# Delta-rule attention with short convolution plus routed expert feed-forward

A Trainium2 kernel in raw Bass, and a series of changes to it. Each change is traced through the code, then its result is given.

A first loop of `NG` = 4 trips normalises the tokens two groups of 512 at a time: vector computes statistics, gpsimd the reciprocal roots, the tensor engine transposes and gate logits, and scalar the second normalised copy. After a routing step, a loop of `B` = 8 trips runs one batch of attention per trip and interleaves `U` = 5 expert tiles with it. The tensor engine fills PSUM banks in the order of `FILLS`, rotating over `NB` = 5 banks, and scalar and vector copy the results out. Expert rows are gathered and scattered by gpsimd DMAs, and a last loop adds them to `res` for sync to store. Order between engines comes from semaphores; `Signal.at(b, n)` gives the threshold for event n of trip b.

## The inputs

The reference program's inputs, by name, type and shape:

~~~text
L0_attn_x: float32 [8, 512, 256]
L0_attn_Wq: float32 [256, 256]
L0_attn_Wk: float32 [256, 256]
L0_attn_Wv: float32 [256, 256]
L0_attn_Wb: float32 [256, 4]
L0_attn_conv_q: float32 [256, 1, 4]
L0_attn_conv_k: float32 [256, 1, 4]
L0_attn_conv_v: float32 [256, 1, 4]
L0_attn_g: float32 [64]
L0_attn_Wo: float32 [256, 256]
L0_ffn_centroids: float32 [8, 256]
L0_ffn_ln_g: float32 [8, 256]
L0_ffn_ln_b: float32 [8, 256]
L0_ffn_w1: float32 [8, 256, 1024]
L0_ffn_b1: float32 [8, 1024]
L0_ffn_w2: float32 [8, 1024, 256]
L0_ffn_b2: float32 [8, 256]
~~~

## The kernel

This version passes the check below. Parts that the changes do not touch are left out, as marked.

~~~python
from contextlib import ExitStack
import numpy as np
import concourse.bass as bass
from concourse import mybir
F32 = mybir.dt.float32
I32 = mybir.dt.int32
ALU = mybir.AluOpType
ACT = mybir.ActivationFunctionType
AX_X = mybir.AxisListType.X
P = 128
B, L, D = 8, 512, 256
NH, HD = 4, 64
CH = 64
E, F = 8, 1024
KS = 4
EPS = 1e-5
T = L // P
NT = B * T
KH = D // P
FC = F // P
NCH = L // CH
TILES = 5 * B
U = TILES // B
LV = [2, 4, 8, 16, 32]
NL = len(LV)
GC = E + NH
CONST = {}
# ... lines 28 to 34 left out
NCONST = _at
# ... lines 36 to 60 left out
FILLS = [(f"proj{p}", "conv", 3 * (p + 1)) for p in range(6)]
# ... lines 62 to 73 left out
FILL_AT = {n: j for j, (n, _, _) in enumerate(FILLS)}
NB = 5
class Signal:
    def __init__(self, sem, per):
        self.sem, self.per = sem, per
    def at(self, b, n):
        return b * self.per + n
def build_program(nc, x, wqkv, wo, gate, convw, g2, lnp, w1, b12, w2, consts, out):
    with ExitStack() as ctx:
        def sb(name, shape, dt=F32):
            return ctx.enter_context(nc.sbuf_tensor(name, shape, dt))
        def sem(name):
            return ctx.enter_context(nc.semaphore(name))
        xn2_dram = nc.dram_tensor("xn2_scratch", [B * L, D], F32).ap()
        xT_dram = nc.dram_tensor("xT_scratch", [B, P, KH * L], F32).ap()
        ffn_dram = nc.dram_tensor("ffn_scratch", [B * L, D], F32).ap()
# ... lines 90 to 96 left out
        CW = sb("CW", [P, 6, KS])
        GW = sb("GW", [P, KH, GC])
        cst = sb("cst", [P, NCONST])
        C = {n: cst[:, at:at + w] for n, (at, w) in CONST.items()}
# ... lines 101 to 114 left out
        k_tok = sb("k_tok", [P, T, D])
        kvb = sb("kvb", [P, T, 2 * D])
        WU = sb("WU", [P, T, 2 * D])
        KW = sb("KW", [P, T, 2 * D])
        sq = [KW[:, 0:2].rearrange("p t (a d) -> p (t a) d", a=2), KW[:, 2:4].rearrange("p t (a d) -> p (t a) d", a=2)]
        ss = sb("ss", [P, 2, T * NH])
        rn = sb("rn", [P, 2, T * NH])
        qk_dot = sb("qk_dot", [P, T])
        tril = sb("tril", [P, 1])
        bet = sb("bet", [P, T, NH])
        Ai = sb("Ai", [P, 2, T])
        negL = sb("negL", [P, T, P])
        negLT = sb("negLT", [P, T, P])
        level = sb("level", [P, 2, T, P])
        M = sb("M", [P, T, P])
        N = sb("N", [P, T, P])
        Y = sb("Y", [P, T, P])
        decay = sb("decay", [P, 2, KH, NCH])
        Sd = sb("Sd", [P, KH, NCH])
# ... lines 134 to 165 left out
        LNP = sb("LNP", [E, 4 * P])
        bank = [ctx.enter_context(nc.psum_tensor(f"bank{i}", [P, 512], F32)) for i in range(8)]
# ... lines 168 to 173 left out
        STEPS = 10
# ... lines 175 to 195 left out
        S = {n: Signal(sem(n), per) for n, per in dict(
# ... lines 197 to 211 left out
        CONST_LOADS = 7
        NG = B // 2
        def ffn_at(b, u, name, n):
            per = ffn[name].per // U
            return b * ffn[name].per + u * per + n
        block = ctx.enter_context(nc.Block())
        @block.sync
        def _(sp):
            xg_v = x.rearrange("(g t p) d -> g p t d", t=T, p=P)
            xn2_v = xn2_dram.rearrange("(g t p) d -> g p t d", t=T, p=P)
            sp.dma_start(res[:, 0:T, :], xg_v[0]).then_inc(x_in[0], 16)
            sp.dma_start(res[:, T:2 * T, :], xg_v[1]).then_inc(x_in[1], 16)
            def store_group(i, r):
                g = 2 * i + r
                sp.wait_ge(xn2_ready.sem, xn2_ready.at(i, r + 1))
                sp.dma_start(xn2_v[bass.ds(g, 1)].rearrange("g p t d -> (g p) t d"), xn2[r]).then_inc(xn2_out[r], 16)
                sp.wait_ge(xTs_act.sem, xTs_act.at(i, r + 1))
                sp.wait_ge(xTs_dve.sem, xTs_dve.at(i, r + 1))
                sp.dma_start(xT_dram[bass.ds(g, 1)].rearrange("g p l -> (g p) l"),
                             xTs[r].rearrange("p a l -> p (a l)")).then_inc(xT_out[r], 16)
            with sp.Fori(0, NG - 1) as i:
                for r in range(2):
                    g = 2 * i + r + 2
                    sp.wait_ge(x_in[r], 16 * (i + 1))
                    sp.dma_start(res[:, bass.ds(g * T, T), :],
                                 xg_v[bass.ds(g, 1)].rearrange("g p t d -> (g p) t d")).then_inc(x_in[r], 16)
                    store_group(i, r)
            for r in range(2):
                store_group(NG - 1, r)
            def load_expert(e):
                s = e % 2
                if e:
                    sp.wait_ge(w_in, 48 * e)
                sp.dma_start(W1[:, s], w1[e].rearrange("(k p) f -> p k f", p=P)).then_inc(w_in, 16)
                sp.dma_start(W2[:, s], w2[e].rearrange("(c p) d -> p c d", p=P)).then_inc(w_in, 16)
                sp.dma_start(B12[:, s], b12[e:e + 1, :].to_broadcast([P, F + D])).then_inc(w_in, 16)
            load_expert(0)
            load_expert(1)
            sp.wait_ge(tables, 3)
            for e in range(2, E):
                sp.wait_ge(ffn["ys"].sem, sp.value_load(end_of[0:1, e - 2:e - 1], min_val=0, max_val=TILES))
                load_expert(e)
            for u in range(U):
                sp.wait_ge(scattered[u], 16 * B)
            y_v = ffn_dram.rearrange("(g t p) d -> g p t d", t=T, p=P)
            out_v = out.rearrange("(g t p) d -> g p t d", t=T, p=P)
            sp.wait_ge(S["res"].sem, 2 * B)
            for r in range(2):
                sp.dma_start(y_back[r][:], y_v[r]).then_inc(y_in[r], 16)
            def store_sum(i, r):
                sp.wait_ge(sum_ready.sem, sum_ready.at(i, r + 1))
                sp.dma_start(out_v[bass.ds(2 * i + r, 1)].rearrange("g p t d -> (g p) t d"),
                             res[:, bass.ds((2 * i + r) * T, T), :]).then_inc(out_done[r], 16)
            with sp.Fori(0, NG - 1) as i:
                for r in range(2):
                    store_sum(i, r)
                    sp.dma_start(y_back[r][:], y_v[bass.ds(2 * i + r + 2, 1)].rearrange("g p t d -> (g p) t d")).then_inc(y_in[r], 16)
            for r in range(2):
                store_sum(NG - 1, r)
            for r in range(2):
                sp.wait_ge(out_done[r], 16 * NG)
        @block.gpsimd
        def _(pool):
            pool.memset(neg_half[:], -0.5).then_inc(half_ready, 1)
            pool.memset(xg[:], 0.0).then_inc(xg_clear, 1)
            pool.wait_ge(half_ready, 1)
            def rsqrt(dst, src):
                return pool.tensor_tensor(dst, src, neg_half[:, 0:src.shape[1]], ALU.pow)
            with pool.Fori(0, NG) as i:
                for r in range(2):
                    g = 2 * i + r
                    for n, (src, dst) in enumerate(((1, 0), (2, 3))):
                        pool.wait_ge(var_ready.sem, var_ready.at(i, 2 * r + n + 1))
                        if n:
                            pool.wait_ge(xn2_ready.sem, xn2_ready.at(i, 0))
                        rsqrt(rstd[:, r, dst], rstd[:, r, src]).then_inc(rsqrt_ready.sem, 1)
                    pool.wait_ge(xn_ready.sem, xn_ready.at(i, r + 1))
                    here = res[:, bass.ds(g * T, T), :]
                    pool.tensor_tensor(here, here, xn[r][:], ALU.add).then_inc(base_ready.sem, 1)
            for r in range(2):
                pool.wait_ge(xn2_out[r], 16 * NG)
            pool.wait_ge(tables, 3)
            pool.wait_ge(xg_clear, 1)
            def plain_wait(s, value):
                value = pool.snap(value)
                pool.wait_ge(half_ready, 1)
                pool.wait_ge(s, value)
            def gather(b, u):
                pool.indirect_dma_start(xg[:, u, :], None, xn2_dram,
                                        bass.IndirectOffsetOnAxis(ap=idg[:, u:u + 1], axis=0),
                                        bounds_check=B * L - 1, oob_is_err=False).then_inc(gathered[u], 16)
            def scatter(b, u):
                plain_wait(ffn["ys"].sem, ffn_at(b, u, "ys", 1))
                pool.indirect_dma_start(ffn_dram, bass.IndirectOffsetOnAxis(ap=idsc[:, u:u + 1], axis=0),
                                        ys[:, u, :], None,
                                        bounds_check=B * L - 1, oob_is_err=False).then_inc(scattered[u], 16)
            def level_mask(b, l):
                if l == 0:
                    pool.wait_ge(S["negLT"].sem, S["negLT"].at(b, 1))
                if l >= 2:
                    pool.wait_ge(fill.sem, fill.at(b, FILL_AT[f"Y{l - 2}"] + 1))
                pool.tensor_tensor(level[:, l % 2], negLT[:],
                                   C[f"level{LV[l]}_T"].unsqueeze(1).to_broadcast([P, T, P]),
                                   ALU.mult).then_inc(S["levelT"].sem, 1)
            with pool.Fori(0, B) as b:
                plain_wait(ffn["xt"].sem, b * U)
                pool.tensor_copy(idg[:], ids[:, bass.ds(b * U, U)]).then_inc(idg_ready.sem, 1)
                plain_wait(idg_ready.sem, idg_ready.at(b, 1))
                for u in range(U):
                    gather(b, u)
                for u in range(U):
                    plain_wait(scattered[u], 16 * b)
                pool.tensor_copy(idsc[:], ids[:, bass.ds(b * U, U)]).then_inc(ids_ready.sem, 1)
                pool.wait_ge(ids_ready.sem, ids_ready.at(b, 1))
                scatter(b, 0)
                pool.wait_ge(S["sumsq"].sem, S["sumsq"].at(b, 2))
                rsqrt(rn[:].rearrange("p c h -> p (c h)"), ss[:].rearrange("p c h -> p (c h)")).then_inc(S["rn"].sem, 1)
                scatter(b, 1)
                level_mask(b, 0)
                level_mask(b, 1)
                scatter(b, 2)
# ... lines 333 to 336 left out
                scatter(b, 4)
                pool.wait_ge(S["rms"].sem, S["rms"].at(b, 1))
                rsqrt(rms[:, 2], rms[:, 1]).then_inc(S["rrms"].sem, 1)
        @block.scalar
        def _(act):
            for dst, src in [(cst[:], consts), (GW[:], gate.rearrange("(k p) c -> p k c", p=P)),
                             (Wqkv[:], wqkv.rearrange("(k p) c -> p k c", p=P)),
                             (Wo[:], wo.rearrange("(k p) c -> p k c", p=P)), (G2[:], g2),
                             (CW[:], convw.rearrange("(c p) k -> p c k", p=P)), (LNP[:], lnp)]:
                act.dma_start(dst, src).then_inc(const_in, 16)
            act.wait_ge(const_in, 16 * CONST_LOADS)
            with act.Fori(0, NG) as i:
                for r in range(2):
                    act.wait_ge(xn_ready.sem, xn_ready.at(i, r + 1))
                    act.wait_ge(rsqrt_ready.sem, rsqrt_ready.at(i, 2 * r + 2))
                    act.wait_ge(xn2_out[r], 16 * i)
                    for t in range(T):
                        last = act.activation(xn2[r][:, t], xn[r][:, t], ACT.Copy, scale=rstd[:, r, 3, t:t + 1])
                    last.then_inc(xn2_ready.sem, 1)
                    act.wait_ge(xT_filled.sem, xT_filled.at(i, 2 * r + 1))
                    act.wait_ge(xT_out[r], 16 * i)
                    act.activation(xTs[r][:, 0], bank[2 * r][:], ACT.Copy).then_inc(xTs_act.sem, 1)
            act.wait_ge(route, 1)
            act.activation(alpha[:], r_amax, ACT.Sigmoid).then_inc(sigm, 1)
            act.activation(beta[:], logits[:, :, E:], ACT.Sigmoid).then_inc(sigm, 1)
            act.activation(Wo[:], Wo[:], ACT.Copy, scale=G2[:]).then_inc(wo_ready, 1)
            for r in range(2):
                act.wait_ge(xT_out[r], 16 * NG)
            act.wait_ge(r_pe, 6)
            act.wait_ge(tables, 3)
            def xln_part(b, u):
                t = b * U + u
                act.wait_ge(ffn["xt"].sem, ffn_at(b, u, "xt", 1))
                for k in range(KH):
                    act.activation(xln[:, k], F2[:, k * P:(k + 1) * P], ACT.Identity,
                                   scale=lnT[:, k, bass.ds(t, 1)],
                                   bias=lnT[:, 2 + k, bass.ds(t, 1)]).then_inc(ffn["xln"].sem, 1)
            def relu_part(b, u):
                act.wait_ge(ffn["ht"].sem, ffn_at(b, u, "ht", 1))
                act.activation(hT[:, 0:4], F2[:].rearrange("p (c q) -> p c q", q=P), ACT.Relu).then_inc(ffn["hT"].sem, 1)
                act.wait_ge(ffn["ht"].sem, ffn_at(b, u, "ht", 2))
                act.activation(hT[:, 4:8], F0[:].rearrange("p (c q) -> p c q", q=P), ACT.Relu).then_inc(ffn["hT"].sem, 1)
            with act.Fori(0, B) as b:
                def filled(name):
                    act.wait_ge(fill.sem, fill.at(b, FILL_AT[name] + 1))
                def src(name):
                    return bank[FILL_AT[name] % NB][:]
                def wait(name, n):
                    act.wait_ge(S[name].sem, S[name].at(b, n))
                act.wait_ge(S["res"].sem, S["res"].at(b, 0))
                act.dma_start(xT[:].rearrange("p a l -> p (a l)"),
                              xT_dram[bass.ds(b, 1)].rearrange("g p l -> (g p) l")).then_inc(xT_in.sem, 16)
                def scale_tap(p):
                    filled(f"proj{p}")
                    if p >= 2:
                        wait("silu", p - 1)
                    act.activation(y[:, p % 2], src(f"proj{p}"), ACT.Copy, scale=CW[:, p, KS - 1:KS]).then_inc(S["scaled"].sem, 1)
                def silu(p):
                    wait("conv", 3 * (p + 1))
                    act.activation(qkvT[:, p], y[:, p % 2], ACT.Silu).then_inc(S["silu"].sem, 1)
                scale_tap(0)
                scale_tap(1)
                xln_part(b, 0)
                silu(0)
                scale_tap(2)
                silu(1)
                scale_tap(3)
                silu(2)
# ... lines 405 to 420 left out
                for n, (name, dst) in enumerate((("knT0", knT[:, 0]), ("knT1", knT[:, 1]),
                                                 ("kbT0", kbT[:, 0]), ("kbT1", kbT[:, 1]))):
                    filled(name)
                    act.activation(dst, src(name), ACT.Copy).then_inc(S["kT"].sem, 1)
                xln_part(b, 2)
                filled("LT")
                act.activation(negLT[:].rearrange("p t q -> p (t q)"), src("LT"), ACT.Copy).then_inc(S["negLT"].sem, 1)
                relu_part(b, 2)
                for l in range(NL):
# ... lines 430 to 433 left out
                    filled(f"Y{l}")
                    act.activation(Y[:].rearrange("p t q -> p (t q)"), src(f"Y{l}"), ACT.Copy).then_inc(S["lvlY"].sem, 1)
                xln_part(b, 4)
                for t in range(T):
                    filled(f"WU{t}")
                    act.activation(WU[:, t], src(f"WU{t}"), ACT.Copy).then_inc(S["WU"].sem, 1)
                relu_part(b, 4)
                wait("o", T)
                act.activation(sq[0], o[:], ACT.Square).then_inc(S["osq"].sem, 1)
                for h in range(KH):
                    filled(f"oT{h}")
                    act.activation(oT[:, h], src(f"oT{h}"), ACT.Copy).then_inc(S["oT"].sem, 1)
        @block.tensor
        def _(pe):
            pe.wait_ge(const_in, 16 * CONST_LOADS)
            with pe.Fori(0, NG) as i:
                for r in range(2):
                    pe.wait_ge(xn_ready.sem, xn_ready.at(i, r + 1))
                    pe.wait_ge(xTs_act.sem, xTs_act.at(i, r) - 1 if r else xTs_act.at(i, 0))
                    pe.wait_ge(xTs_dve.sem, xTs_dve.at(i, r) - 1 if r else xTs_dve.at(i, 0))
                    for k in range(KH):
                        for t in range(T):
                            last = pe.transpose(bank[2 * r + k][:, t * P:(t + 1) * P], xn[r][:, t, k * P:(k + 1) * P], ident)
                        last.then_inc(xT_filled.sem, 1)
                    pe.wait_ge(xTs_act.sem, xTs_act.at(i, r + 1))
                    pe.wait_ge(xTs_dve.sem, xTs_dve.at(i, r + 1))
                    pe.wait_ge(logits_ready.sem, logits_ready.at(i, r))
                    for t in range(T):
                        for k in range(KH):
                            last = pe.matmul(bank[4][:, t * GC:(t + 1) * GC], xTs[r][:, k, t * P:(t + 1) * P], GW[:, k],
                                             start=k == 0, stop=k == KH - 1)
                    last.then_inc(gate_filled.sem, 1)
            pe.wait_ge(route, 4)
            hot = r_hot.rearrange("p t e -> p (t e)")
            pe.matmul(bank[0][:, 0:NT * E], C["before"], hot, start=True, stop=True).then_inc(r_pe, 1)
            pe.matmul(bank[1][:, 0:NT * E], C["ones"], hot, start=True, stop=True).then_inc(r_pe, 1)
            pe.wait_ge(hothi_ready, 1)
            for n in range(NT):
                if n % 8 == 0:
                    pe.wait_ge(hotlo_ready, n // 8 + 1)
                last = pe.matmul(bank[2][:, 0:TILES], r_hotlo[:, n % 8], r_hothi[:, n], start=n == 0, stop=n == NT - 1)
                if n % 8 == 7:
                    last.then_inc(hotlo_used, 1)
            pe.wait_ge(tables, 2)
            for n in range(4):
                pe.matmul(bank[3][:, n * TILES:(n + 1) * TILES], LNP[:, n * P:(n + 1) * P], r_oht[0:E, :],
                          start=True, stop=True).then_inc(r_pe, 1)
            pe.wait_ge(tables, 3)
            pe.wait_ge(wo_ready, 1)
            pe.wait_ge(sd_clear, 1)
            def ffn_x(b, u):
                pe.wait_ge(gathered[u], 16 * (b + 1))
                for k in range(KH):
                    last = pe.transpose(F2[:, k * P:(k + 1) * P], xg[:, u, k * P:(k + 1) * P], ident)
                last.then_inc(ffn["xt"].sem, 1)
            def ffn_up(b, u):
                t = b * U + u
                slot = pe.value_load(slot_of[0:1, bass.ds(t, 1)], min_val=0, max_val=1)
                need = pe.value_load(need_of[0:1, bass.ds(t, 1)], min_val=48, max_val=48 * E)
                pe.wait_ge(w_in, need)
                pe.wait_ge(ffn["xln"].sem, ffn_at(b, u, "xln", 2))
                pe.wait_ge(ffn["ys"].sem, t)
                for n, dst in enumerate((F0, F1)):
                    for k in range(KH):
                        last = pe.matmul(dst[:], xln[:, k], W1[:, bass.ds(slot, 1), k, n * 512:(n + 1) * 512].rearrange("p s f -> p (s f)"),
                                         start=k == 0, stop=k == KH - 1)
                    last.then_inc(ffn["h"].sem, 1)
                return slot
            def ffn_turn(b, u):
                for n, dst in enumerate((F2, F0)):
                    pe.wait_ge(ffn["hs"].sem, ffn_at(b, u, "hs", n + 1))
                    for c in range(4):
                        last = pe.transpose(dst[:, c * P:(c + 1) * P], hs[:, (4 * n + c) * P:(4 * n + c + 1) * P], ident)
                    last.then_inc(ffn["ht"].sem, 1)
            def ffn_down(b, u, slot):
                pe.wait_ge(ffn["hT"].sem, ffn_at(b, u, "hT", 1))
                for c in range(FC):
                    if c == 4:
                        pe.wait_ge(ffn["hT"].sem, ffn_at(b, u, "hT", 2))
                    last = pe.matmul(F1[:, 0:D], hT[:, c], W2[:, bass.ds(slot, 1), c, :].rearrange("p s d -> p (s d)"),
                                     start=c == 0, stop=c == FC - 1)
                last.then_inc(ffn["y"].sem, 1)
            with pe.Fori(0, B) as b:
                reached = {}
                def wait(name, n):
                    if reached.get(name, 0) < n:
                        reached[name] = n
                        pe.wait_ge(S[name].sem, S[name].at(b, n))
                def into(name):
                    j = FILL_AT[name]
                    if j >= NB:
                        _, reader, n = FILLS[j - NB]
                        wait(reader, n)
                    return bank[j % NB]
                def done(last):
                    last.then_inc(fill.sem, 1)
                def proj(p):
                    dst = into(f"proj{p}")
                    for k in range(KH):
                        last = pe.matmul(dst[:], Wqkv[:, k, p * P:(p + 1) * P], xT[:, k], start=k == 0, stop=k == KH - 1)
                    done(last)
                def to_tokens(c, kind, n):
                    dst = into(kind + ("01", "23")[n])
                    wait("silu", 2 * c + 2)
                    for t in range(2):
                        for k in range(KH):
                            last = pe.transpose(dst[:, t * D + k * P:t * D + (k + 1) * P],
                                                qkvT[:, 2 * c + k, (2 * n + t) * P:(2 * n + t + 1) * P], ident)
                    done(last)
                def turn_half(name, src):
                    dst = into(name)
                    for t in range(T):
                        last = pe.transpose(dst[:, t * P:(t + 1) * P], src(t), ident)
                    done(last)
                def four(name, lhsT, rhs):
                    dst = into(name)
                    for t in range(T):
                        last = pe.matmul(dst[:, t * P:(t + 1) * P], lhsT(t), rhs(t), start=True, stop=True)
                    done(last)
                def join(l):
                    wait("levelT", l + 1)
                    wait("lvlM", l + 1)
                    four(f"Y{l}", lambda t: level[:, l % 2, t], lambda t: M[:, t])
                def joined(l):
                    wait("lvlY", l + 1)
                    wait("lvlN", l + 1)
                    if l < NL - 1:
                        four(f"M{l}", lambda t: N[:, t], lambda t: Y[:, t])
                    four(f"N{l}", lambda t: Y[:, t], lambda t: N[:, t])
                pe.wait_ge(S["res"].sem, S["res"].at(b, 0))
                ffn_x(b, 0)
                pe.wait_ge(xT_in.sem, xT_in.at(b, 16))
# ... lines 566 to 655 left out
        def _(dve):
            dve.memset(Sd[:], 0.0).then_inc(sd_clear, 1)
            with dve.Fori(0, NG) as i:
                for r in range(2):
                    g = 2 * i + r
                    n = [STEPS * r]
                    def step(ins):
                        n[0] += 1
                        ins.then_inc(stat.sem, 1)
                    def stepped():
                        dve.wait_ge(stat.sem, stat.at(i, n[0]))
                    dve.wait_ge(x_in[r], 16 * (i + 1))
                    dve.wait_ge(xn2_ready.sem, xn2_ready.at(i, 0))
                    for t in range(T):
                        step(dve.bn_stats(stats[:, r, t], res[:, bass.ds(g * T + t, 1), :].rearrange("p t d -> p (t d)")))
                    at = dve.snap(stat.at(i, n[0]))
                    dve.wait_ge(sd_clear, 1)
                    dve.wait_ge(stat.sem, at)
                    for t in range(T):
                        last = dve.bn_aggr(mv[:, r, t], stats[:, r, t])
                    step(last)
                    stepped()
                    var, rs, sv = mv[:, r, :, 1], rstd[:, r, 0], rstd[:, r, 4]
                    dve.tensor_single_scalar(rstd[:, r, 1], var, EPS, ALU.add).then_inc(var_ready.sem, 1)
                    dve.wait_ge(base_ready.sem, base_ready.at(i, 0))
                    dve.wait_ge(gate_filled.sem, gate_filled.at(i, 0))
                    dve.wait_ge(rsqrt_ready.sem, rsqrt_ready.at(i, 2 * r + 1))
                    for t in range(T):
                        last = dve.tensor_scalar(xn[r][:, t], res[:, bass.ds(g * T + t, 1), :].rearrange("p t d -> p (t d)"),
                                                 mv[:, r, t, 0:1], rs[:, t:t + 1], ALU.subtract, ALU.mult)
                        if t < 3:
                            step(last)
                    last.then_inc(xn_ready.sem, 1)
                    step(dve.tensor_tensor(sv, rs, rs, ALU.mult))
                    stepped()
                    step(dve.tensor_tensor(sv, sv, var, ALU.mult))
                    stepped()
                    dve.tensor_single_scalar(rstd[:, r, 2], sv, EPS, ALU.add).then_inc(var_ready.sem, 1)
                    assert n[0] == STEPS * (r + 1), n
                    dve.wait_ge(xT_filled.sem, xT_filled.at(i, 2 * r + 2))
                    dve.wait_ge(xT_out[r], 16 * i)
                    dve.tensor_copy(xTs[r][:, 1], bank[2 * r + 1][:]).then_inc(xTs_dve.sem, 1)
                    dve.wait_ge(gate_filled.sem, gate_filled.at(i, r + 1))
                    dve.tensor_copy(logits[:, bass.ds(g * T, T), :].rearrange("p t c -> p (t c)"),
                                    bank[4][:, 0:T * GC]).then_inc(logits_ready.sem, 1)
            k = [0]
            def link(ins):
                k[0] += 1
                ins.then_inc(route, 1)
                dve.wait_ge(route, k[0])
            def over_e(a):
                return a.unsqueeze(2).to_broadcast([P, NT, E])
            dve.wait_ge(const_in, 16 * CONST_LOADS)
            dve.wait_ge(logits_ready.sem, 2 * NG)
            aff = logits[:, :, 0:E]
            iota_e = C["iota_e"].unsqueeze(1).to_broadcast([P, NT, E])
# ... lines 712 to 766 left out
            dve.wait_ge(r_pe, 6)
            dve.tensor_copy(lnT[:].rearrange("p a t -> p (a t)"), bank[3][:, 0:4 * TILES]).then_inc(tables, 1)
            dve.wait_ge(tables, 3)
            dve.wait_ge(sigm, 2)
            dve.wait_ge(sd_clear, 1)
            def hs_part(b, u):
                t = b * U + u
                slot = dve.value_load(slot_of[0:1, bass.ds(t, 1)], min_val=0, max_val=1)
                for n, bk in enumerate((F0, F1)):
                    dve.wait_ge(ffn["h"].sem, ffn_at(b, u, "h", n + 1))
                    dve.tensor_tensor(hs[:, n * 512:(n + 1) * 512], bk[:],
                                      B12[:, bass.ds(slot, 1), n * 512:(n + 1) * 512].rearrange("p s f -> p (s f)"),
                                      ALU.add).then_inc(ffn["hs"].sem, 1)
                return slot
            def ys_part(b, u, slot):
                dve.wait_ge(ffn["y"].sem, ffn_at(b, u, "y", 1))
                dve.wait_ge(scattered[u], 16 * b)
                dve.tensor_tensor(ys[:, u], F1[:, 0:D], B12[:, bass.ds(slot, 1), F:].rearrange("p s f -> p (s f)"),
                                  ALU.add).then_inc(ffn["ys"].sem, 1)
            with dve.Fori(0, B) as b:
                def filled(name):
                    dve.wait_ge(fill.sem, fill.at(b, FILL_AT[name] + 1))
                def src(name):
                    return bank[FILL_AT[name] % NB][:]
                def wait(name, n):
                    dve.wait_ge(S[name].sem, S[name].at(b, n))
                def conv(p):
                    wait("scaled", p + 1)
                    for s in range(1, KS):
                        if s > 1:
                            wait("conv", 3 * p + s - 1)
                        dve.scalar_tensor_tensor(y[:, p % 2, s:], src(f"proj{p}")[:, 0:L - s], CW[:, p, KS - 1 - s:KS - s],
                                                 y[:, p % 2, s:], ALU.mult, ALU.add).then_inc(S["conv"].sem, 1)
                def heads(a):
                    return a.rearrange("p t (h d) -> p (t h) d", h=NH)
                def per_head(a):
                    return a.unsqueeze(2).to_broadcast([P, T * NH, HD])
                conv(0)
                conv(1)
                s0 = hs_part(b, 0)
                conv(2)
                conv(3)
                conv(4)
                ys_part(b, 0, s0)
                conv(5)
                dve.tensor_copy(tril[:], C["tril"][:, bass.ds(b, 1)]).then_inc(S["tril"].sem, 1)
                dve.tensor_copy(bet[:], beta[:, bass.ds(b * T, T), :]).then_inc(S["rkb"].sem, 1)
                for n in range(2):
                    wait("squares", n + 1)
                    dve.tensor_reduce(ss[:, n], heads(sq[n]), AX_X, ALU.add).then_inc(S["sumsq"].sem, 1)
                    if n == 0:
                        s1 = hs_part(b, 1)
                wait("rn", 1)
                dve.tensor_tensor(heads(k_tok[:]), heads(k_tok[:]), per_head(rn[:, 1]), ALU.mult).then_inc(S["kn"].sem, 1)
                wait("kn", 1)
                wait("rkb", 1)
                kv_heads = kvb[:].rearrange("p t (c h d) -> p c t h d", c=2, h=NH)
                bb = bet[:].unsqueeze(3).to_broadcast([P, T, NH, HD])
                dve.tensor_tensor(kv_heads[:, 0], k_tok[:].rearrange("p t (h d) -> p t h d", h=NH), bb, ALU.mult).then_inc(S["kb"].sem, 1)
                for n, name in enumerate(("v01", "v23")):
                    filled(name)
                    dve.tensor_tensor(kv_heads[:, 1, 2 * n:2 * n + 2], src(name).rearrange("p (t h d) -> p t h d", t=2, h=NH),
                                      bb[:, 2 * n:2 * n + 2], ALU.mult).then_inc(S["vb"].sem, 1)
                ys_part(b, 1, s1)
                dve.tensor_tensor(heads(q_tok[:]), heads(q_tok[:]), per_head(rn[:, 0]), ALU.mult).then_inc(S["qn"].sem, 1)
                wait("qn", 1)
                for t in range(T):
# ... lines 834 to 841 left out
                def bcast(c):
                    return C[c].unsqueeze(1).to_broadcast([P, T, P])
                def tiles(name):
                    return src(name).rearrange("p (t q) -> p t q", q=P)
# ... lines 846 to 855 left out
                def joined(l):
                    if l < NL - 1:
                        filled(f"M{l}")
                        wait("lvlM", l + 1)
                        dve.tensor_tensor(M[:], tiles(f"M{l}"), M[:], ALU.add).then_inc(S["lvlM"].sem, 1)
                    filled(f"N{l}")
                    wait("lvlN", l + 1)
                    dve.tensor_tensor(N[:], tiles(f"N{l}"), N[:], ALU.add).then_inc(S["lvlN"].sem, 1)
# ... lines 864 to 873 left out
                for t in range(T):
                    wait("WU", t + 1)
                    dve.tensor_tensor(KW[:, t].rearrange("p (c d) -> p c d", c=2), WU[:, t].rearrange("p (c d) -> p c d", c=2),
                                      k_tok[:, t].unsqueeze(1).to_broadcast([P, 2, D]), ALU.mult).then_inc(S["KW"].sem, 1)
                wait("Ai", 2)
                for t in range(T):
# ... lines 880 to 890 left out
                dve.tensor_copy(Sw[:].rearrange("p h c w -> p (h c) w"),
                                Sd[:].rearrange("p h c -> p (h c)").unsqueeze(2).to_broadcast([P, KH * NCH, CH])).then_inc(S["Sw"].sem, 1)
                ys_part(b, 4, s4)
                wait("P", T)
                for n, name in enumerate(("S01", "S23")):
                    filled(name)
                    two = o[:, 2 * n:2 * n + 2].rearrange("p t d -> p (t d)")
                    dve.tensor_tensor(two, src(name), two, ALU.mult).then_inc(S["o_inter"].sem, 1)
                for t in range(T):
                    if t % 2 == 0:
# ... lines 901 to 904 left out
                wait("oss", 1)
                dve.tensor_scalar(rms[:, 1], rms[:, 0], 1.0 / HD, EPS, ALU.mult, ALU.add).then_inc(S["rms"].sem, 1)
                wait("rrms", 1)
                dve.tensor_tensor(heads(o[:]), heads(o[:]), per_head(rms[:, 2]), ALU.mult).then_inc(S["on"].sem, 1)
                for n, name in enumerate(("out01", "out23")):
                    filled(name)
                    here = res[:, bass.ds(b * T + 2 * n, 2), :].rearrange("p t d -> p (t d)")
                    dve.tensor_tensor(here, src(name), here, ALU.add).then_inc(S["res"].sem, 1)
            with dve.Fori(0, NG) as i:
                for r in range(2):
# ... lines 915 to 919 left out
                    dve.wait_ge(tail_step.sem, tail_step.at(i, r + 1))
                    dve.tensor_tensor(here, y_back[r][:], here, ALU.add).then_inc(sum_ready.sem, 1)
_NAMES = ["x", "wqkv", "wo", "gate", "convw", "g2", "lnp", "w1", "b12", "w2", "consts"]
def kernel(**inputs):
# ... lines 924 to 941 left out
    for n in _NAMES:
        arrays[f"in_{n}"] = np.ascontiguousarray(lay[n])
        args.append(nc.dram_tensor(f"in_{n}", lay[n].shape, F32, kind="ExternalInput").ap())
    out = nc.dram_tensor("out_0", (B * L, D), F32, kind="ExternalOutput").ap()
# ... lines 946 to 949 left out
~~~

## The check

Each version is built for the chip and then run in the instruction-level simulator with its race detector on. The run must end, and the outputs must be finite and agree with the reference within bounds. A version can fail by a data race (a PSUM bank conflict among them), a semaphore race, a deadlock, NaN or inf, wrong values, a read of memory that it has not written, or a refusal by the build. The simulator fills memory that was never written with NaN and refuses most reads of bytes that still belong to an earlier tile.

## Change 1, to the kernel above

~~~diff
--- before.py
+++ after.py
@@ -255,7 +255,7 @@
                 sp.wait_ge(scattered[u], 16 * B)
             y_v = ffn_dram.rearrange("(g t p) d -> g p t d", t=T, p=P)
             out_v = out.rearrange("(g t p) d -> g p t d", t=T, p=P)
-            sp.wait_ge(S["res"].sem, 2 * B)
+            sp.wait_ge(S["res"].sem, S["res"].at(B, 0))
             for r in range(2):
                 sp.dma_start(y_back[r][:], y_v[r]).then_inc(y_in[r], 16)
             def store_sum(i, r):
@@ -277,17 +277,20 @@
             pool.wait_ge(half_ready, 1)
             def rsqrt(dst, src):
                 return pool.tensor_tensor(dst, src, neg_half[:, 0:src.shape[1]], ALU.pow)
-            with pool.Fori(0, NG) as i:
+            def norm_group(i, r, first=False):
+                for n, (src, dst) in enumerate(((1, 0), (2, 3))):
+                    pool.wait_ge(var_ready.sem, var_ready.at(i, 2 * r + n + 1))
+                    if n and not first:
+                        pool.wait_ge(xn2_ready.sem, xn2_ready.at(i, 0))
+                    rsqrt(rstd[:, r, dst], rstd[:, r, src]).then_inc(rsqrt_ready.sem, 1)
+                pool.wait_ge(xn_ready.sem, xn_ready.at(i, r + 1))
+                here = res[:, bass.ds((2 * i + r) * T, T), :]
+                pool.tensor_tensor(here, here, xn[r][:], ALU.add).then_inc(base_ready.sem, 1)
+            for r in range(2):
+                norm_group(0, r, first=True)
+            with pool.Fori(1, NG) as i:
                 for r in range(2):
-                    g = 2 * i + r
-                    for n, (src, dst) in enumerate(((1, 0), (2, 3))):
-                        pool.wait_ge(var_ready.sem, var_ready.at(i, 2 * r + n + 1))
-                        if n:
-                            pool.wait_ge(xn2_ready.sem, xn2_ready.at(i, 0))
-                        rsqrt(rstd[:, r, dst], rstd[:, r, src]).then_inc(rsqrt_ready.sem, 1)
-                    pool.wait_ge(xn_ready.sem, xn_ready.at(i, r + 1))
-                    here = res[:, bass.ds(g * T, T), :]
-                    pool.tensor_tensor(here, here, xn[r][:], ALU.add).then_inc(base_ready.sem, 1)
+                    norm_group(i, r)
             for r in range(2):
                 pool.wait_ge(xn2_out[r], 16 * NG)
             pool.wait_ge(tables, 3)
~~~

The change writes the sync engine's wait on `S["res"]` through `Signal.at`, and moves the gpsimd norm loop body into `norm_group`, peeling its first iteration without the `xn2_ready` wait. Two things are to be checked: whether `S["res"].at(B, 0)` equals the full count that vector adds to `S["res"]`, and whether each `rsqrt` into `rstd[:, r, 3]` in the peeled groups has no earlier reader to wait for.

`Signal.at(b, n)` returns `b * self.per + n`, so the new threshold is 8 times `per`. Vector adds one to `S["res"]` for "out01" and one for "out23" in each of eight trips, 16 in all. The tensor engine opens trip b with `S["res"].at(b, 0)`, when only 2b increments exist, so a `per` above 2 would stop the passing kernel at b = 1. A `per` of 1 would let proj0 to proj3 refill their banks while vector still reads "out23" from one of them. So `per` is 2 and the threshold is 16, which equals `2 * B`.

Scalar reads `scale=rstd[:, r, 3, t:t + 1]` only after `rsqrt_ready.at(i, 2 * r + 2)`, which the write of that slice raises. In trip 0 the two values of r name different slices, and the old threshold `xn2_ready.at(0, 0)` was 0, met at once. The peeled writes therefore have no earlier reader. From i = 1, `first` is False and the wait remains. Two peeled groups and three trips of two make the same eight groups in the same order.

Verdict: it passes the check.

Result: the version passed the check.

## Change 2, to the kernel above

This one passes the check and is taken as given; a later change starts from it.

~~~diff
--- before.py
+++ after.py
@@ -668,9 +668,8 @@
                     dve.wait_ge(xn2_ready.sem, xn2_ready.at(i, 0))
                     for t in range(T):
                         step(dve.bn_stats(stats[:, r, t], res[:, bass.ds(g * T + t, 1), :].rearrange("p t d -> p (t d)")))
-                    at = dve.snap(stat.at(i, n[0]))
                     dve.wait_ge(sd_clear, 1)
-                    dve.wait_ge(stat.sem, at)
+                    stepped()
                     for t in range(T):
                         last = dve.bn_aggr(mv[:, r, t], stats[:, r, t])
                     step(last)
~~~

## Change 3, on top of change 2

~~~diff
--- before.py
+++ after.py
@@ -121,7 +121,6 @@
         rn = sb("rn", [P, 2, T * NH])
         qk_dot = sb("qk_dot", [P, T])
         tril = sb("tril", [P, 1])
-        bet = sb("bet", [P, T, NH])
         Ai = sb("Ai", [P, 2, T])
         negL = sb("negL", [P, T, P])
         negLT = sb("negLT", [P, T, P])
@@ -292,16 +291,13 @@
                 pool.wait_ge(xn2_out[r], 16 * NG)
             pool.wait_ge(tables, 3)
             pool.wait_ge(xg_clear, 1)
-            def plain_wait(s, value):
-                value = pool.snap(value)
-                pool.wait_ge(half_ready, 1)
-                pool.wait_ge(s, value)
             def gather(b, u):
                 pool.indirect_dma_start(xg[:, u, :], None, xn2_dram,
                                         bass.IndirectOffsetOnAxis(ap=idg[:, u:u + 1], axis=0),
                                         bounds_check=B * L - 1, oob_is_err=False).then_inc(gathered[u], 16)
             def scatter(b, u):
-                plain_wait(ffn["ys"].sem, ffn_at(b, u, "ys", 1))
+                pool.wait_ge(half_ready, 1)
+                pool.wait_ge(ffn["ys"].sem, ffn_at(b, u, "ys", 1))
                 pool.indirect_dma_start(ffn_dram, bass.IndirectOffsetOnAxis(ap=idsc[:, u:u + 1], axis=0),
                                         ys[:, u, :], None,
                                         bounds_check=B * L - 1, oob_is_err=False).then_inc(scattered[u], 16)
@@ -314,13 +310,16 @@
                                    C[f"level{LV[l]}_T"].unsqueeze(1).to_broadcast([P, T, P]),
                                    ALU.mult).then_inc(S["levelT"].sem, 1)
             with pool.Fori(0, B) as b:
-                plain_wait(ffn["xt"].sem, b * U)
+                pool.wait_ge(half_ready, 1)
+                pool.wait_ge(ffn["xt"].sem, b * U)
                 pool.tensor_copy(idg[:], ids[:, bass.ds(b * U, U)]).then_inc(idg_ready.sem, 1)
-                plain_wait(idg_ready.sem, idg_ready.at(b, 1))
+                pool.wait_ge(half_ready, 1)
+                pool.wait_ge(idg_ready.sem, idg_ready.at(b, 1))
                 for u in range(U):
                     gather(b, u)
+                pool.wait_ge(half_ready, 1)
                 for u in range(U):
-                    plain_wait(scattered[u], 16 * b)
+                    pool.wait_ge(scattered[u], 16 * b)
                 pool.tensor_copy(idsc[:], ids[:, bass.ds(b * U, U)]).then_inc(ids_ready.sem, 1)
                 pool.wait_ge(ids_ready.sem, ids_ready.at(b, 1))
                 scatter(b, 0)
@@ -388,8 +387,6 @@
                               xT_dram[bass.ds(b, 1)].rearrange("g p l -> (g p) l")).then_inc(xT_in.sem, 16)
                 def scale_tap(p):
                     filled(f"proj{p}")
-                    if p >= 2:
-                        wait("silu", p - 1)
                     act.activation(y[:, p % 2], src(f"proj{p}"), ACT.Copy, scale=CW[:, p, KS - 1:KS]).then_inc(S["scaled"].sem, 1)
                 def silu(p):
                     wait("conv", 3 * (p + 1))
@@ -514,11 +511,8 @@
                                      start=c == 0, stop=c == FC - 1)
                 last.then_inc(ffn["y"].sem, 1)
             with pe.Fori(0, B) as b:
-                reached = {}
                 def wait(name, n):
-                    if reached.get(name, 0) < n:
-                        reached[name] = n
-                        pe.wait_ge(S[name].sem, S[name].at(b, n))
+                    pe.wait_ge(S[name].sem, S[name].at(b, n))
                 def into(name):
                     j = FILL_AT[name]
                     if j >= NB:
@@ -809,7 +803,7 @@
                 ys_part(b, 0, s0)
                 conv(5)
                 dve.tensor_copy(tril[:], C["tril"][:, bass.ds(b, 1)]).then_inc(S["tril"].sem, 1)
-                dve.tensor_copy(bet[:], beta[:, bass.ds(b * T, T), :]).then_inc(S["rkb"].sem, 1)
+                beta_b = beta[:, bass.ds(b * T, T), :]
                 for n in range(2):
                     wait("squares", n + 1)
                     dve.tensor_reduce(ss[:, n], heads(sq[n]), AX_X, ALU.add).then_inc(S["sumsq"].sem, 1)
@@ -817,10 +811,11 @@
                         s1 = hs_part(b, 1)
                 wait("rn", 1)
                 dve.tensor_tensor(heads(k_tok[:]), heads(k_tok[:]), per_head(rn[:, 1]), ALU.mult).then_inc(S["kn"].sem, 1)
+                dve.tensor_copy(rn[:, 1].rearrange("p (t h) -> p t h", h=NH), beta_b).then_inc(S["rkb"].sem, 1)
                 wait("kn", 1)
                 wait("rkb", 1)
                 kv_heads = kvb[:].rearrange("p t (c h d) -> p c t h d", c=2, h=NH)
-                bb = bet[:].unsqueeze(3).to_broadcast([P, T, NH, HD])
+                bb = rn[:, 1].rearrange("p (t h) -> p t h", h=NH).unsqueeze(3).to_broadcast([P, T, NH, HD])
                 dve.tensor_tensor(kv_heads[:, 0], k_tok[:].rearrange("p t (h d) -> p t h d", h=NH), bb, ALU.mult).then_inc(S["kb"].sem, 1)
                 for n, name in enumerate(("v01", "v23")):
                     filled(name)
~~~

The change keeps the per-batch `beta` in `rn[:, 1]` instead of `bet`, drops the `silu` wait in `scale_tap`, inlines `plain_wait`, and removes the tensor engine's `reached` filter. Two things are to be checked: whether the `k_tok` multiply has read `rn[:, 1]` before the copy overwrites it, and whether `silu(p - 2)` has read `y[:, p % 2]` before `scale_tap(p)` rewrites it.

The `k_tok` multiply reads `per_head(rn[:, 1])` and adds to `S["kn"]`. The new copy into `rn[:, 1]` is the next vector instruction, and `wait("kn", 1)` stands after it. No semaphore separates that read from that write, which is one fault.

On scalar the queue is `scale_tap(0)`, `scale_tap(1)`, `xln_part(b, 0)`, `silu(0)`, `scale_tap(2)`. `silu(0)` reads `y[:, 0]`, and `scale_tap(2)` writes `y[:, 2 % 2]`, the same half. Its one remaining wait is `filled("proj2")`, a fill count of 3. The tensor engine raises that after `proj(2)`, whose index 2 is below `NB` = 5, so `into` waits for no reader. That count says nothing about `silu(0)`. The ScalarE page of the Trainium skill states that back-to-back ACTIVATEs overlap, so issue order does not end the earlier read.

This race is met first. Vector's `conv(2)` waits for `scaled` at 3, which `scale_tap(2)` itself supplies, and the `rn` copy stands behind `conv(2)` in vector's queue. The write to `y` is unordered against the read by `silu(0)`.

Verdict: it fails with a data race.

Result: the version failed with a data race.

~~~text
RaceCondition: Single-core race (core 0)
WRITE(y) without proper synchronization with prior op READ(y) which is Activation instruction #56, but this WRITE is only synchronized with Activation instructions through #55.
Prior Instruction I-575 : ACT Activation wait:S[conv]>=R[Activation_tmp_572] out=[dt.float32@qkvT_set:[[3072, 128], [1, 512]]] in=[dt.float32@y_set:[[1024, 128], [1, 512]], 0, 1, 0] func=ActivationFunctionType.Silu  update:S[silu]++1
Current Instruction I-579 : ACT Activation wait:S[fill]>=R[Activation_tmp_576] out=[dt.float32@y_set:[[1024, 128], [1, 512]]] in=[dt.float32@bank2_set:[[512, 128], [1, 512]], 0, dt.float32@CW_set+11:[[24, 128], [1, 1]], 0] func=ActivationFunctionType.Copy  update:S[scaled]++1
~~~

## Change 4, to the kernel above

~~~diff
--- before.py
+++ after.py
@@ -810,7 +810,7 @@
                 ys_part(b, 0, s0)
                 conv(5)
                 dve.tensor_copy(tril[:], C["tril"][:, bass.ds(b, 1)]).then_inc(S["tril"].sem, 1)
-                dve.tensor_copy(bet[:], beta[:, bass.ds(b * T, T), :]).then_inc(S["rkb"].sem, 1)
+                beta_b = beta[:, bass.ds(b * T, T), :]
                 for n in range(2):
                     wait("squares", n + 1)
                     dve.tensor_reduce(ss[:, n], heads(sq[n]), AX_X, ALU.add).then_inc(S["sumsq"].sem, 1)
@@ -818,6 +818,7 @@
                         s1 = hs_part(b, 1)
                 wait("rn", 1)
                 dve.tensor_tensor(heads(k_tok[:]), heads(k_tok[:]), per_head(rn[:, 1]), ALU.mult).then_inc(S["kn"].sem, 1)
+                dve.tensor_copy(rn[:, 1].rearrange("p (t h) -> p t h", h=NH), beta_b).then_inc(S["rkb"].sem, 1)
                 wait("kn", 1)
                 wait("rkb", 1)
                 kv_heads = kvb[:].rearrange("p t (c h d) -> p c t h d", c=2, h=NH)
~~~

The change removes the vector engine's copy of `beta` into `bet` and instead copies that slice into `rn[:, 1]` after the `k_tok` normalisation, incrementing `S["rkb"]` there. Two things are to be checked: whether the buffer read through `bb` holds the current batch's `beta` values, and whether the `k_tok` multiply has read `rn[:, 1]` before the copy overwrites it.

`bb` is still `bet[:].unsqueeze(3).to_broadcast([P, T, NH, HD])`, while the copy that filled `bet` is gone and `beta` now goes into `rn[:, 1]`. The multiplies that read `bb` would therefore take `bet` without this batch's values. That is one fault, and its first reader is the `S["kb"]` multiply, behind `wait("kn", 1)` and `wait("rkb", 1)`.

Ahead of those waits stand two neighbouring vector instructions. The `k_tok` multiply reads the 16 values of `rn[:, 1]`, each spread over `HD` = 64 elements, so the sixteenth is needed up to the last of 1024 elements. It adds to `S["kn"]` on completion. The copy that rewrites those 16 values follows directly, and `wait("kn", 1)` comes after it. All operands of both start at the first partition. By the VectorE page of the Trainium skill such an instruction is not held until the earlier one has finished.

Queue order thus does not end the multiply's reads, and no semaphore does. The write to `rn[:, 1]` races with that read, before the unwritten `bet` is reached.

Verdict: it fails with a data race.

Result: the version failed with a data race.

~~~text
RaceCondition: Single-core race (core 0)
WRITE(rn) without proper synchronization with prior op READ(rn) which is DVE instruction #217, but this WRITE is only synchronized with DVE instructions through #216.
Prior Instruction I-2300 : DVE TensorTensor wait:S[rn]>=R[DVE_tmp_2297] out=[dt.float32@k_tok_set:[[1024, 128], [1, 1024]]] in=[dt.float32@k_tok_set:[[1024, 128], [1, 1024]], dt.float32@rn_set+16:[[32, 128], [1, 16], [0, 64]]] op=AluOpType.mult  update:S[kn]++1
Current Instruction I-2301 : DVE TensorCopy out=[dt.float32@rn_set+16:[[32, 128], [1, 16]]] in=[dt.float32@beta_set:R[DVE_tmp_2308][[128, 128], [1, 16]]]  update:S[rkb]++1
~~~
